# A change to a kernel

A Trainium2 kernel in Tile for eight cores. Each change is traced through the code before it is run; then its result is given, and at the end why.

## The inputs

From the reference program:

~~~python
kernel_name = 'mk_decoder_preln_d1_seqx_r8_0d26a7'
~~~

The reference program's inputs, by name, type and shape, before any split over the cores:

~~~text
x: bfloat16 [4, 256, 256]
ctx_1024: bfloat16 [4, 256, 128]
L0_attn_q_w: bfloat16 [256, 256]
L0_attn_q_b: bfloat16 [256]
L0_attn_k_w: bfloat16 [256, 256]
L0_attn_k_b: bfloat16 [256]
L0_attn_v_w: bfloat16 [256, 256]
L0_attn_v_b: bfloat16 [256]
L0_attn_o_w: bfloat16 [256, 256]
L0_attn_o_b: bfloat16 [256]
L0_xattn_Wq: bfloat16 [128, 128]
L0_xattn_bq: bfloat16 [128]
L0_xattn_Wk: bfloat16 [128, 128]
L0_xattn_bk: bfloat16 [128]
L0_ffn_W1: bfloat16 [1024, 256]
L0_ffn_W2: bfloat16 [256, 1024]
L0_ffn_W3: bfloat16 [1024, 256]
~~~

## The kernel

This version passes the check below.

~~~python
import ml_dtypes
import numpy as np
import concourse.bass as bass
from concourse import mybir
BF = mybir.dt.bfloat16
F32 = mybir.dt.float32
ALU = mybir.AluOpType
ACT = mybir.ActivationFunctionType
AX = mybir.AxisListType
ENG = mybir.EngineType
CORES = ("core_a", "core_b", "hbm")
def input_shard_spec():
    return {
        "x": (("core_a", "core_b"), None, None),
        "ctx_1024": (("core_a", "core_b"), None, None),
        "L0_ffn_W1": (CORES, None),
        "L0_ffn_W3": (CORES, None),
        "L0_ffn_W2": (CORES, None),
    }
def _hadamard(n):
    h = np.ones((1, 1), np.float32)
    while h.shape[0] < n:
        h = np.block([[h, h], [h, -h]])
    return h
def _signs():
    h8 = _hadamard(8)
    s = np.zeros((32, 4, 2, 8, 32), np.float32)
    for d in range(32):
        for jj in range(4):
            for jl in range(2):
                s[d, jj, jl, :, d] = h8[:, 2 * jj + jl]
    return s.reshape(128, 512)
def kernel(tc, ins, outs):
    nc = tc.nc
    out = outs[0]
    bf = ml_dtypes.bfloat16
    c1_np = np.concatenate([np.eye(128), np.kron(np.eye(8), np.ones((16, 16)))], axis=1).astype(bf)
    c2_np = np.concatenate([_hadamard(128) / 32.0, _signs()], axis=1).astype(bf)
    c3_np = np.zeros((128, 2, 257), np.float32)
    for m in range(2):
        c3_np[:, m, m * 128 : (m + 1) * 128] = np.eye(128)
    c3_np[:, :, 0:256] -= 1.0 / 256
    c3_np[:, :, 256] = 1.0 / 256
    c1_dram = nc.inline_tensor(c1_np, name="c1")
    c2_dram = nc.inline_tensor(c2_np, name="c2")
    c3_dram = nc.inline_tensor(c3_np.astype(bf), name="c3")
    V, S, T, G = nc.vector, nc.scalar, nc.tensor, nc.gpsimd
    def row(ap):
        return ap.rearrange("(a d) -> a d", a=1)
    with (
        tc.sbuf_pool(name="sb", bufs=1) as sb,
        tc.psum_pool(name="pm", bufs=4) as p_m,
        tc.psum_pool(name="pw", bufs=2) as p_w,
        tc.psum_pool(name="pe", bufs=1) as p_e,
        tc.psum_pool(name="pf", bufs=1) as p_f,
        tc.manual_schedule(engines={ENG.PE, ENG.Activation, ENG.DVE, ENG.Pool}),
    ):
        def ps(pool, shape, dtype=F32):
            return pool.tile(shape, dtype, name="bank", tag="bank")
        def tile(name, shape, dtype=BF):
            return sb.tile(shape, dtype, name=name)
        w13a = tile("w13a", [128, 8, 2, 2, 128])
        w2a = tile("w2a", [128, 8, 256])
        every = tile("every", [128, 8, 256])
        xb = tile("xb", [128, 2, 256])
        wkT = tile("wkT", [128, 2, 256])
        wvT = tile("wvT", [128, 2, 256])
        wqT = tile("wqT", [128, 2, 256])
        won = tile("won", [128, 2, 256])
        c1 = tile("c1s", [128, 256])
        c2 = tile("c2s", [128, 640])
        cx = tile("cx", [128, 2, 128])
        wxq = tile("wxq", [128, 128])
        wxk = tile("wxk", [128, 128])
        cI = tile("cI", [128, 2, 257])
        w13s = tile("w13s", [128, 2, 2, 128])
        w2n = tile("w2n", [128, 256])
        def wrows(ap):
            return ap.rearrange("(c p) i -> p c i", p=128)
        SP = nc.sync
        half = T.snap(T.partition_id() % 2)
        SP.dma_start(out=xb[:], in_=ins["x"][0].rearrange("(h p) d -> p h d", p=128))
        S.dma_start(out=c1[:], in_=c1_dram[:, :])
        SP.dma_start(out=cx[:], in_=ins["ctx_1024"][0].rearrange("(h p) c -> p h c", p=128))
        SP.dma_start_transpose(out=wkT[:], in_=ins["L0_attn_k_w"][:, :])
        SP.dma_start_transpose(out=wqT[:], in_=ins["L0_attn_q_w"][:, :])
        SP.dma_start_transpose(out=wvT[:], in_=ins["L0_attn_v_w"][:, :])
        SP.dma_start_transpose(out=w13s[:, 0], in_=ins["L0_ffn_W1"][:, :])
        SP.dma_start_transpose(out=w13s[:, 1], in_=ins["L0_ffn_W3"][:, :])
        ident, mask = c1[:, 0:128], c1[:, 128:256]
        had, sgn = c2[:, 0:128], c2[:, 128:640].rearrange("p (l f) -> p l f", l=2)
        S.preload_act_table_set("natural_log_exp_and_others")
        S.dma_start(out=won[:], in_=wrows(ins["L0_attn_o_w"]))
        dum = tile("dum", [128, 256])
        kb = tile("kb", [128, 256])
        vb = tile("vb", [128, 256])
        qb = tile("qb", [128, 256])
        ob = tile("ob", [128, 256])
        obcol = tile("obcol", [128, 2])
        nmean = tile("nmean", [128, 257])
        bq = tile("bq", [128, 1])
        ones2 = tile("ones2", [128, 128])
        sd = tile("sd", [128, 2, 128])
        sdT = tile("sdT", [128, 2, 128])
        onec = tile("onec", [128, 1])
        vext = tile("vext", [128, 2, 2, 129])
        for z in (dum, kb, qb, vb, ob):
            V.memset(z[:], 0.0)
            if z is kb or z is qb:
                V.memset(z[0:2, :], 1.0)
        V.memset(ones2[:], 0.0)
        V.memset(ones2[0:2, :], 1.0)
        V.memset(sd[:], 0.0)
        V.memset(nmean[:, 0:256], -1.0 / 256)
        V.memset(nmean[:, 256:257], 1.0 / 256)
        V.memset(onec[:], 1.0 / 256)
        V.memset(vext[:, :, :, 128:129], 1.0)
        G.dma_start(out=wxq[:], in_=ins["L0_xattn_Wq"][:, :])
        G.dma_start(out=wxk[:], in_=ins["L0_xattn_Wk"][:, :])
        G.dma_start(out=kb[0:1, :], in_=row(ins["L0_attn_k_b"]))
        G.dma_start(out=bq[:], in_=ins["L0_xattn_bq"].rearrange("(d a) -> d a", a=1))
        G.dma_start(out=ob[0:1, :], in_=row(ins["L0_attn_o_b"]))
        G.dma_start(out=qb[0:1, :], in_=row(ins["L0_attn_q_b"]))
        G.dma_start(out=obcol[:], in_=ins["L0_attn_o_b"].rearrange("(j d) -> d j", d=128))
        G.dma_start(out=vb[0:1, :], in_=row(ins["L0_attn_v_b"]))
        G.dma_start(out=w2n[:], in_=ins["L0_ffn_W2"].rearrange("d (j f) -> (d j) f", j=4))
        G.dma_start(out=c2[:], in_=c2_dram[:, :])
        G.dma_start(out=cI[:], in_=c3_dram[:, :, :])
        pdum = ps(p_f, [128, 256])
        def warm(n):
            for _ in range(n):
                T.matmul(pdum[:], dum[:, 0:128], dum[:], start=True, stop=True)
        warm(10)
        st = tile("st", [128, 2, 6], F32)
        mv = tile("mv", [128, 2, 2], F32)
        lnv = tile("lnv", [128, 2], F32)
        rs = tile("rs", [128, 2], F32)
        xc = tile("xc", [128, 2, 256])
        xr = tile("xr", [128, 2, 256])
        xcT = tile("xcT", [128, 2, 2, 128])
        dg = tile("dg", [128, 2, 128])
        ctxT = tile("ctxT", [128, 256])
        mm_ = tile("mm", [128, 128])
        u_ = tile("u", [128, 1], F32)
        rT = tile("rT", [128, 256])
        woT = tile("woT", [128, 2, 256])
        woTc = tile("woTc", [128, 2, 257])
        def t_weight(pool, src):
            p_ = ps(pool, [128, 2, 256], BF)
            for c in range(2):
                for j in range(2):
                    T.transpose(p_[:, c, j * 128 : (j + 1) * 128], src[:, j, c * 128 : (c + 1) * 128], ident)
            return p_
        for h in range(2):
            V.bn_stats(out=st[:, h, :], in_=xb[:, h, :])
        for h in range(2):
            V.bn_aggr(out=mv[:, h, :], in_=st[:, h, :])
            V.tensor_scalar(out=xc[:, h, :], in0=xb[:, h, :], scalar1=mv[:, h, 0:1], scalar2=None, op0=ALU.subtract)
        pxT = [None, None]
        def t_x(h):
            pxT[h] = ps(p_m, [128, 2, 128], BF)
            for c in range(2):
                T.transpose(pxT[h][:, c, :], xc[:, h, c * 128 : (c + 1) * 128], ident)
            V.tensor_copy(out=xcT[:, h], in_=pxT[h][:])
        G.tensor_tensor(out=xr[:], in0=xb[:], in1=xc[:], op=ALU.subtract)
        S.activation(out=lnv[:], in_=mv[:, :, 1], func=ACT.Ln, bias=1e-5)
        S.activation(out=sd[:, :, 0:2], in_=lnv[:].unsqueeze(2).to_broadcast([128, 2, 2]), func=ACT.Exp, scale=0.5)
        S.activation(out=rs[:], in_=lnv[:], func=ACT.Exp, scale=-0.5)
        t_x(0)
        t_x(1)
        pcx = ps(p_w, [128, 256], BF)
        for h in range(2):
            T.transpose(pcx[:, h * 128 : (h + 1) * 128], cx[:, h, :], ident)
        S.copy(out=ctxT[:], in_=pcx[:])
        psd = ps(p_w, [128, 2, 128], BF)
        for h in range(2):
            T.transpose(psd[:, h, :], sd[:, h, :], ident)
        V.tensor_copy(out=sdT[:], in_=psd[:])
        nrs = tile("nrs", [128, 2], F32)
        V.tensor_scalar(out=nrs[:], in0=rs[:], scalar1=-1.0, scalar2=None, op0=ALU.mult)
        for h in range(2):
            V.tensor_scalar(out=dg[:, h, :], in0=ident, scalar1=rs[:, h : h + 1], scalar2=None, op0=ALU.mult)
        kp = tile("kp", [128, 2, 256])
        ek = tile("ek", [128, 2, 256], F32)
        xqT = tile("xqT", [128, 2, 128])
        qp = tile("qp", [128, 2, 128])
        eq = tile("eq", [128, 2, 128], F32)
        pkv = []
        def k_mm(h):
            p_ = ps(p_m, [128, 256])
            pkv.append(p_)
            for c in range(2):
                T.matmul(p_[:], xcT[:, h, c, :], wkT[:, c, :], start=(c == 0), stop=False)
            if h == 0:
                k_mm_bias(0)
        def k_mm_bias(h):
            T.matmul(pkv[h][:], sdT[:, h, :], kb[:], start=False, stop=True)
        def v_mm(pool, h):
            p_ = ps(pool, [128, 256])
            for c in range(2):
                T.matmul(p_[:], xcT[:, h, c, :], wvT[:, c, :], start=(c == 0), stop=False)
            T.matmul(p_[:], sdT[:, h, :], vb[:], start=False, stop=True)
            return p_
        def k_relu(h):
            S.activation(out=ek[:, h, :], in_=pkv[h][:], func=ACT.Relu, scale=nrs[:, h : h + 1], bias=1.0)
        def k_exp(h):
            S.activation(out=ek[:, h, :], in_=ek[:, h, :], func=ACT.Exp, scale=-1.0)
        def k_max(h):
            V.scalar_tensor_tensor(out=kp[:, h, :], in0=pkv[h][:], scalar=rs[:, h : h + 1], in1=ek[:, h, :], op0=ALU.mult, op1=ALU.max)
        def v_out(h, p_):
            S.activation(
                out=vext[:, h, :, 0:128], in_=p_[:].rearrange("p (c e) -> p c e", c=2), func=ACT.Copy, scale=rs[:, h : h + 1]
            )
        xcf, dgf = xc[:].rearrange("p h d -> p (h d)"), dg[:].rearrange("p h t -> p (h t)")
        mx = tile("mx", [128, 2], F32)
        sm = tile("sm", [128, 2], F32)
        pr = tile("pr", [128, 2, 256])
        dgs = tile("dgs", [128, 2, 257])
        aT = tile("aT", [128, 2, 257])
        wos = tile("wos", [128, 2], F32)
        def e_exp(m):
            S.activation(out=pr[:, m, :], in_=pen[:, m, :], func=ACT.Exp, bias=mx[:, m : m + 1], accum_out=sm[:, m : m + 1])
        def e_diag(m):
            V.reciprocal(out=sm[:, m : m + 1], in_=sm[:, m : m + 1])
            V.tensor_scalar(out=dgs[:, m, :], in0=cI[:, m, :], scalar1=sm[:, m : m + 1], scalar2=None, op0=ALU.mult)
        k_mm(0)
        k_relu(0)
        pM = ps(p_e, [128, 129])
        T.matmul(pM[:, 0:128], wxq[:], wxk[:], start=True, stop=True)
        T.matmul(pM[:, 128:129], wxk[:], bq[:], start=True, stop=True)
        S.copy(out=mm_[:], in_=pM[:, 0:128])
        k_mm(1)
        pxq = ps(p_w, [128, 2, 128])
        for c in range(2):
            T.matmul(pxq[:, c, :], xcf[:, bass.ds(half * 256 + c * 128, 128)], dgf[:, bass.ds(half * 128, 128)], start=True, stop=True)
        k_mm_bias(1)
        V.tensor_copy(out=xqT[:], in_=pxq[:])
        pwo = t_weight(p_w, won)
        V.tensor_copy(out=woT[:], in_=pwo[:])
        V.tensor_copy(out=u_[:], in_=pM[:, 128:129])
        k_relu(1)
        k_exp(0)
        pR = ps(p_w, [128, 258])
        T.matmul(pR[:, 0:256], mm_[:], ctxT[:], start=True, stop=True)
        for c in range(2):
            for j in range(2):
                T.matmul(pR[:, 256 + c : 257 + c], won[:, j, c * 128 : (c + 1) * 128], onec[:], start=(j == 0), stop=(j == 1))
        k_exp(1)
        V.tensor_copy(out=wos[:], in_=pR[:, 256:258])
        V.tensor_copy(out=woTc[:, :, 256], in_=pR[:, 256:258])
        V.tensor_scalar(out=rT[:], in0=pR[:, 0:256], scalar1=u_[:], scalar2=None, op0=ALU.add)
        for c in range(2):
            G.tensor_scalar(out=woTc[:, c, 0:256], in0=woT[:, c, :], scalar1=wos[:, c : c + 1], scalar2=None, op0=ALU.subtract)
        cc_ctx = tc.collective(
            replica_groups=[list(range(8))], shared_outs=[w13a[:], w2a[:], every[:]], sems=6
        )
        cc = cc_ctx.__enter__()
        inc13 = cc.remote_dma_broadcast_einops(
            w13a[:].rearrange("p r w c h -> p r (w c h)"), w13s[:].rearrange("p w c h -> p (w c h)"),
            remote_sem=cc.sems[0], repeat="R p f -> S p R f",
        )
        k_max(0)
        pq = ps(p_m, [128, 2, 128])
        for j in range(2):
            T.matmul(pq[:, j, :], qb[:, j * 128 : (j + 1) * 128], ones2[:], start=True, stop=False)
            for c in range(2):
                T.matmul(pq[:, j, :], wqT[:, c, j * 128 : (j + 1) * 128], xqT[:, c, :], start=False, stop=(c == 1))
        S.activation(out=eq[:], in_=pq[:], func=ACT.Relu, scale=-1.0, bias=1.0)
        pv0 = v_mm(p_m, 0)
        v_out(0, pv0)
        pv1 = v_mm(p_w, 1)
        v_out(1, pv1)
        pen = ps(p_e, [128, 2, 256])
        for m in range(2):
            T.matmul(pen[:, m, :], rT[:, m * 128 : (m + 1) * 128], ctxT[:], start=True, stop=True)
        w2u = tile("w2u", [128, 256])
        w2s = tile("w2s", [128, 256])
        pu = ps(p_w, [128, 256])
        for l in range(2):
            T.matmul(pu[:], w2n[:, l * 128 : (l + 1) * 128], sgn[:, l, :], start=(l == 0), stop=(l == 1))
        S.activation(out=eq[:], in_=eq[:], func=ACT.Exp, scale=-1.0)
        S.copy(out=w2u[:], in_=pu[:])
        k_max(1)
        V.tensor_reduce(out=mx[:], in_=pen[:], axis=AX.X, op=ALU.max, negate=True)
        e_exp(0)
        e_exp(1)
        kvbd = tile("kvbd", [128, 2, 128])
        kz = tile("kz", [128, 2, 128])
        an = tile("an", [128, 2, 128])
        ksum = tile("ksum", [128, 2], F32)
        rz = tile("rz", [128, 2, 128], F32)
        pk = ps(p_m, [128, 2, 129])
        for c in range(2):
            for h in range(2):
                T.matmul(pk[:, c, :], kp[:, h, c * 128 : (c + 1) * 128], vext[:, h, c, :], start=(h == 0), stop=(h == 1))
        V.tensor_copy(out=ksum[:], in_=pk[:, :, 128])
        V.tensor_tensor(out=qp[:], in0=eq[:], in1=pq[:], op=ALU.max)
        for c in range(2):
            V.tensor_scalar(out=kz[:, c, :], in0=mask, scalar1=ksum[:, c : c + 1], scalar2=None, op0=ALU.mult)
        V.tensor_tensor(out=kvbd[:], in0=pk[:, :, 0:128], in1=mask.unsqueeze(1).to_broadcast([128, 2, 128]), op=ALU.mult)
        p1 = ps(p_m, [128, 257])
        for c in range(2):
            T.matmul(p1[:], obcol[:, c : c + 1].to_broadcast([128, 128]), nmean[:], start=(c == 0), stop=False)
        T.matmul(p1[:, 0:256], ident, xcf[:, bass.ds(half * 256, 256)], start=False, stop=False)
        T.matmul(p1[:, 0:256], ones2[:], ob[:], start=False, stop=False)
        pz = ps(p_m, [128, 2, 128])
        for c in range(2):
            T.matmul(pz[:, c, :], kz[:, c, :], qp[:, c, :], start=True, stop=True)
        p1T = ps(p_m, [128, 2, 128])
        for j in range(2):
            T.matmul(p1T[:, j, :], xcf[:, bass.ds(half * 256 + j * 128, 128)], ident, start=(j == 0), stop=False)
            T.matmul(p1T[:, j, :], ob[:, j * 128 : (j + 1) * 128], ones2[:], start=False, stop=False)
            for c in range(2):
                T.matmul(p1T[:, j, :], nmean[:, 0:128], obcol[:, c : c + 1].to_broadcast([128, 128]), start=False, stop=False)
        pa = ps(p_m, [128, 2, 128])
        for c in range(2):
            T.matmul(pa[:, c, :], kvbd[:, c, :], qp[:, c, :], start=True, stop=True)
        pv2 = ps(p_w, [128, 256])
        T.matmul(pv2[:], had, w2u[:], start=True, stop=True)
        S.activation(out=rz[:], in_=pz[:], func=ACT.Ln, bias=1e-6)
        S.activation(out=rz[:], in_=rz[:], func=ACT.Exp, scale=-1.0)
        S.copy(out=w2s[:], in_=pv2[:])
        inc2 = cc.remote_dma_broadcast_einops(w2a[:], w2s[:], remote_sem=cc.sems[1], repeat="R p f -> S p R f")
        e_diag(0)
        e_diag(1)
        pat = []
        for n in range(2):
            pat.append(ps((p_e, p_w)[n], [128, 257]))
            for m in range(2):
                T.matmul(pat[n][:], pr[:, m, n * 128 : (n + 1) * 128], dgs[:, m, :], start=(m == 0), stop=(m == 1))
        V.tensor_tensor(out=an[:], in0=pa[:], in1=rz[:], op=ALU.mult)
        for c in range(2):
            T.matmul(p1[:], an[:, c, :], woTc[:, c, :], start=False, stop=(c == 1))
        for j in range(2):
            for c in range(2):
                T.matmul(p1T[:, j, :], woTc[:, c, j * 128 : (j + 1) * 128], an[:, c, :], start=False, stop=(j == 1 and c == 1))
        x1T = tile("x1T", [128, 2, 128])
        x1 = tile("x1", [128, 257], F32)
        st2 = tile("st2", [128, 6], F32)
        mv2 = tile("mv2", [128, 2], F32)
        rs2 = tile("rs2", [128, 1], F32)
        m2 = tile("m2", [128, 1], F32)
        S.copy(out=aT[:, 0, :], in_=pat[0][:])
        V.tensor_copy(out=aT[:, 1, :], in_=pat[1][:])
        V.bn_stats(out=st2[:], in_=p1[:, 0:256])
        S.copy(out=x1T[:], in_=p1T[:])
        V.bn_aggr(out=mv2[:], in_=st2[:])
        S.activation(out=rs2[:], in_=mv2[:, 1:2], func=ACT.Ln, bias=1e-5)
        S.activation(out=rs2[:], in_=rs2[:], func=ACT.Exp, scale=-0.5)
        V.tensor_copy(out=x1[:], in_=p1[:])
        p_x = ps(p_w, [128, 256])
        T.matmul(p_x[:], ident, xr[:].rearrange("p h d -> p (h d)")[:, bass.ds(half * 256, 256)], start=True, stop=True)
        py = ps(p_m, [128, 257])
        for c in range(2):
            T.matmul(py[:], x1T[:, c, :], aT[:, c, :], start=(c == 0), stop=(c == 1))
        x2 = tile("x2", [128, 256])
        x2r = tile("x2r", [128, 256], F32)
        V.scalar_tensor_tensor(out=x2[:], in0=py[:, 0:256], scalar=rs2[:], in1=x1[:, 0:256], op0=ALU.mult, op1=ALU.add)
        st3 = tile("st3", [128, 6], F32)
        mv3 = tile("mv3", [128, 2], F32)
        rs3 = tile("rs3", [128, 1], F32)
        rs3b = tile("rs3b", [128, 1])
        x2T = tile("x2T", [128, 2, 128])
        x3T = tile("x3T", [128, 2, 128])
        warm(4)
        p3 = ps(p_e, [128, 2, 128], BF)
        for c in range(2):
            T.transpose(p3[:, c, :], x2[:, c * 128 : (c + 1) * 128], ident)
        S.copy(out=x2T[:], in_=p3[:])
        V.bn_stats(out=st3[:], in_=x2[:])
        V.bn_aggr(out=mv3[:], in_=st3[:])
        S.activation(out=rs3[:], in_=mv3[:, 1:2], func=ACT.Ln, bias=1e-5)
        S.activation(out=rs3b[:], in_=rs3[:], func=ACT.Exp, scale=-0.5)
        S.preload_act_table_set("silu_and_others")
        V.scalar_tensor_tensor(out=m2[:], in0=py[:, 256:257], scalar=rs2[:], in1=x1[:, 256:257], op0=ALU.mult, op1=ALU.add)
        V.scalar_tensor_tensor(out=x2r[:], in0=p_x[:], scalar=m2[:], in1=x2[:], op0=ALU.add, op1=ALU.add)
        cc.wait_inc(cc.sems[0], inc13, acquire=[w13a[:]])
        cc.wait_inc(cc.sems[1], inc2, acquire=[w2a[:]])
        gs = tile("gs", [128, 8, 128])
        hT = tile("hT", [128, 8, 128])
        def up(dst, w, j, src):
            for c in range(2):
                T.matmul(dst, w13a[:, j, w, c, :], src[:, c, :], start=(c == 0), stop=(c == 1))
        pl = [ps(p_w, [128, 4, 128]) for _ in range(2)]
        for j in range(3):
            up(pl[j // 4][:, j % 4, :], 1, j, x2T)
        prs = ps(p_e, [128, 128])
        T.matmul(prs[:], rs3b[:].to_broadcast([128, 128]), ident, start=True, stop=True)
        V.tensor_tensor(out=x3T[:], in0=x2T[:], in1=prs[:].unsqueeze(1).to_broadcast([128, 2, 128]), op=ALU.mult)
        V.tensor_copy(out=rs3[:], in_=rs3b[:])
        for j in range(3, 8):
            up(pl[j // 4][:, j % 4, :], 1, j, x2T)
        ls = tile("ls", [128, 6, 128])
        V.tensor_copy(out=ls[:, 0:4, :], in_=pl[0][:])
        V.tensor_copy(out=ls[:, 4:6, :], in_=pl[1][:, 0:2, :])
        pf = ps(p_f, [128, 256])
        def down(j):
            T.matmul(
                pf[:].rearrange("p (r d) -> p r d", r=8), hT[:, j, :], w2a[:, :, j * 32 : (j + 1) * 32],
                start=(j == 0), stop=(j == 7),
            )
        for b, n in ((0, 2), (2, 2), (4, 2), (6, 1), (7, 1)):
            pg = ps(p_m if b < 7 else p_e, [128, n, 128])
            for i in range(n):
                up(pg[:, i, :], 0, b + i, x3T)
            S.activation(out=gs[:, b : b + n, :], in_=pg[:], func=ACT.Silu)
            V.tensor_tensor(
                out=hT[:, b : b + n, :], in0=ls[:, b : b + n, :] if b < 6 else pl[1][:, b - 4 : b - 4 + n, :],
                in1=gs[:, b : b + n, :], op=ALU.mult,
            )
        for j in range(8):
            down(j)
        xf = tile("xf", [128, 256])
        V.scalar_tensor_tensor(out=xf[:], in0=pf[:], scalar=rs3[:], in1=x2r[:], op0=ALU.mult, op1=ALU.add)
        pieces = [slice(0, 16), slice(16, 53), slice(53, 90), slice(90, 128)]
        incs = [
            cc.remote_dma_broadcast_einops(every[p], xf[p], remote_sem=cc.sems[2 + k], repeat="R p f -> S p R f")
            for k, p in enumerate(pieces)
        ]
        for k, p in enumerate(pieces):
            cc.wait_inc(cc.sems[2 + k], incs[k], acquire=[every[p]])
        cc_ctx.__exit__(None, None, None)
        for k, p in enumerate(pieces):
            SP.dma_start(out=out.rearrange("b (h p) d -> p (b h) d", p=128)[p], in_=every[p])
~~~

## The check

Each version is built for the chip and then run in the instruction-level simulator with its race detector on. The run must end, and the outputs must be finite and agree with the reference within bounds. A version can fail by a data race, a semaphore race, a deadlock, NaN or inf, wrong values, a read of memory that it has not written, or a refusal by the build. The simulator fills memory that was never written with NaN and refuses most reads of bytes that still belong to an earlier tile. Tile gives a tile its slot at its first write; tiles of one tag take their slots in the order in which the code first writes them, while other ready work may be reordered; a deadlock over slots is found when the kernel is built.

## Change 1, to the kernel above

~~~diff
--- before.py
+++ after.py
@@ -75,22 +75,20 @@
         cI = tile("cI", [128, 2, 257])
         w13s = tile("w13s", [128, 2, 2, 128])
         w2n = tile("w2n", [128, 256])
-        def wrows(ap):
-            return ap.rearrange("(c p) i -> p c i", p=128)
         SP = nc.sync
         half = T.snap(T.partition_id() % 2)
         SP.dma_start(out=xb[:], in_=ins["x"][0].rearrange("(h p) d -> p h d", p=128))
         S.dma_start(out=c1[:], in_=c1_dram[:, :])
         SP.dma_start(out=cx[:], in_=ins["ctx_1024"][0].rearrange("(h p) c -> p h c", p=128))
         SP.dma_start_transpose(out=wkT[:], in_=ins["L0_attn_k_w"][:, :])
+        SP.dma_start_transpose(out=wvT[:], in_=ins["L0_attn_v_w"][:, :])
         SP.dma_start_transpose(out=wqT[:], in_=ins["L0_attn_q_w"][:, :])
-        SP.dma_start_transpose(out=wvT[:], in_=ins["L0_attn_v_w"][:, :])
         SP.dma_start_transpose(out=w13s[:, 0], in_=ins["L0_ffn_W1"][:, :])
         SP.dma_start_transpose(out=w13s[:, 1], in_=ins["L0_ffn_W3"][:, :])
         ident, mask = c1[:, 0:128], c1[:, 128:256]
         had, sgn = c2[:, 0:128], c2[:, 128:640].rearrange("p (l f) -> p l f", l=2)
         S.preload_act_table_set("natural_log_exp_and_others")
-        S.dma_start(out=won[:], in_=wrows(ins["L0_attn_o_w"]))
+        S.dma_start(out=won[:], in_=ins["L0_attn_o_w"].rearrange("(c p) i -> p c i", p=128))
         dum = tile("dum", [128, 256])
         kb = tile("kb", [128, 256])
         vb = tile("vb", [128, 256])
@@ -100,32 +98,27 @@
         nmean = tile("nmean", [128, 257])
         bq = tile("bq", [128, 1])
         ones2 = tile("ones2", [128, 128])
-        sd = tile("sd", [128, 2, 128])
-        sdT = tile("sdT", [128, 2, 128])
-        onec = tile("onec", [128, 1])
         vext = tile("vext", [128, 2, 2, 129])
-        for z in (dum, kb, qb, vb, ob):
+        for z in (dum, kb, vb, qb, ob):
             V.memset(z[:], 0.0)
             if z is kb or z is qb:
                 V.memset(z[0:2, :], 1.0)
         V.memset(ones2[:], 0.0)
         V.memset(ones2[0:2, :], 1.0)
-        V.memset(sd[:], 0.0)
         V.memset(nmean[:, 0:256], -1.0 / 256)
         V.memset(nmean[:, 256:257], 1.0 / 256)
-        V.memset(onec[:], 1.0 / 256)
         V.memset(vext[:, :, :, 128:129], 1.0)
         G.dma_start(out=wxq[:], in_=ins["L0_xattn_Wq"][:, :])
         G.dma_start(out=wxk[:], in_=ins["L0_xattn_Wk"][:, :])
+        G.dma_start(out=bq[:], in_=ins["L0_xattn_bq"].rearrange("(d a) -> d a", a=1))
         G.dma_start(out=kb[0:1, :], in_=row(ins["L0_attn_k_b"]))
-        G.dma_start(out=bq[:], in_=ins["L0_xattn_bq"].rearrange("(d a) -> d a", a=1))
+        G.dma_start(out=vb[0:1, :], in_=row(ins["L0_attn_v_b"]))
+        G.dma_start(out=qb[0:1, :], in_=row(ins["L0_attn_q_b"]))
+        G.dma_start(out=cI[:], in_=c3_dram[:, :, :])
         G.dma_start(out=ob[0:1, :], in_=row(ins["L0_attn_o_b"]))
-        G.dma_start(out=qb[0:1, :], in_=row(ins["L0_attn_q_b"]))
         G.dma_start(out=obcol[:], in_=ins["L0_attn_o_b"].rearrange("(j d) -> d j", d=128))
-        G.dma_start(out=vb[0:1, :], in_=row(ins["L0_attn_v_b"]))
         G.dma_start(out=w2n[:], in_=ins["L0_ffn_W2"].rearrange("d (j f) -> (d j) f", j=4))
         G.dma_start(out=c2[:], in_=c2_dram[:, :])
-        G.dma_start(out=cI[:], in_=c3_dram[:, :, :])
         pdum = ps(p_f, [128, 256])
         def warm(n):
             for _ in range(n):
@@ -133,124 +126,96 @@
         warm(10)
         st = tile("st", [128, 2, 6], F32)
         mv = tile("mv", [128, 2, 2], F32)
-        lnv = tile("lnv", [128, 2], F32)
         rs = tile("rs", [128, 2], F32)
-        xc = tile("xc", [128, 2, 256])
-        xr = tile("xr", [128, 2, 256])
-        xcT = tile("xcT", [128, 2, 2, 128])
-        dg = tile("dg", [128, 2, 128])
+        xn = tile("xn", [128, 2, 256])
+        xc = tile("xc", [128, 2, 257])
+        xnT = tile("xnT", [128, 2, 2, 128])
         ctxT = tile("ctxT", [128, 256])
         mm_ = tile("mm", [128, 128])
         u_ = tile("u", [128, 1], F32)
         rT = tile("rT", [128, 256])
-        woT = tile("woT", [128, 2, 256])
         woTc = tile("woTc", [128, 2, 257])
-        def t_weight(pool, src):
-            p_ = ps(pool, [128, 2, 256], BF)
-            for c in range(2):
-                for j in range(2):
-                    T.transpose(p_[:, c, j * 128 : (j + 1) * 128], src[:, j, c * 128 : (c + 1) * 128], ident)
-            return p_
-        for h in range(2):
-            V.bn_stats(out=st[:, h, :], in_=xb[:, h, :])
-        for h in range(2):
-            V.bn_aggr(out=mv[:, h, :], in_=st[:, h, :])
-            V.tensor_scalar(out=xc[:, h, :], in0=xb[:, h, :], scalar1=mv[:, h, 0:1], scalar2=None, op0=ALU.subtract)
-        pxT = [None, None]
-        def t_x(h):
-            pxT[h] = ps(p_m, [128, 2, 128], BF)
-            for c in range(2):
-                T.transpose(pxT[h][:, c, :], xc[:, h, c * 128 : (c + 1) * 128], ident)
-            V.tensor_copy(out=xcT[:, h], in_=pxT[h][:])
-        G.tensor_tensor(out=xr[:], in0=xb[:], in1=xc[:], op=ALU.subtract)
-        S.activation(out=lnv[:], in_=mv[:, :, 1], func=ACT.Ln, bias=1e-5)
-        S.activation(out=sd[:, :, 0:2], in_=lnv[:].unsqueeze(2).to_broadcast([128, 2, 2]), func=ACT.Exp, scale=0.5)
-        S.activation(out=rs[:], in_=lnv[:], func=ACT.Exp, scale=-0.5)
-        t_x(0)
-        t_x(1)
-        pcx = ps(p_w, [128, 256], BF)
-        for h in range(2):
-            T.transpose(pcx[:, h * 128 : (h + 1) * 128], cx[:, h, :], ident)
-        S.copy(out=ctxT[:], in_=pcx[:])
-        psd = ps(p_w, [128, 2, 128], BF)
-        for h in range(2):
-            T.transpose(psd[:, h, :], sd[:, h, :], ident)
-        V.tensor_copy(out=sdT[:], in_=psd[:])
-        nrs = tile("nrs", [128, 2], F32)
-        V.tensor_scalar(out=nrs[:], in0=rs[:], scalar1=-1.0, scalar2=None, op0=ALU.mult)
-        for h in range(2):
-            V.tensor_scalar(out=dg[:, h, :], in0=ident, scalar1=rs[:, h : h + 1], scalar2=None, op0=ALU.mult)
         kp = tile("kp", [128, 2, 256])
         ek = tile("ek", [128, 2, 256], F32)
-        xqT = tile("xqT", [128, 2, 128])
         qp = tile("qp", [128, 2, 128])
         eq = tile("eq", [128, 2, 128], F32)
-        pkv = []
-        def k_mm(h):
-            p_ = ps(p_m, [128, 256])
-            pkv.append(p_)
-            for c in range(2):
-                T.matmul(p_[:], xcT[:, h, c, :], wkT[:, c, :], start=(c == 0), stop=False)
-            if h == 0:
-                k_mm_bias(0)
-        def k_mm_bias(h):
-            T.matmul(pkv[h][:], sdT[:, h, :], kb[:], start=False, stop=True)
-        def v_mm(pool, h):
-            p_ = ps(pool, [128, 256])
-            for c in range(2):
-                T.matmul(p_[:], xcT[:, h, c, :], wvT[:, c, :], start=(c == 0), stop=False)
-            T.matmul(p_[:], sdT[:, h, :], vb[:], start=False, stop=True)
-            return p_
-        def k_relu(h):
-            S.activation(out=ek[:, h, :], in_=pkv[h][:], func=ACT.Relu, scale=nrs[:, h : h + 1], bias=1.0)
-        def k_exp(h):
-            S.activation(out=ek[:, h, :], in_=ek[:, h, :], func=ACT.Exp, scale=-1.0)
-        def k_max(h):
-            V.scalar_tensor_tensor(out=kp[:, h, :], in0=pkv[h][:], scalar=rs[:, h : h + 1], in1=ek[:, h, :], op0=ALU.mult, op1=ALU.max)
-        def v_out(h, p_):
-            S.activation(
-                out=vext[:, h, :, 0:128], in_=p_[:].rearrange("p (c e) -> p c e", c=2), func=ACT.Copy, scale=rs[:, h : h + 1]
-            )
-        xcf, dgf = xc[:].rearrange("p h d -> p (h d)"), dg[:].rearrange("p h t -> p (h t)")
         mx = tile("mx", [128, 2], F32)
         sm = tile("sm", [128, 2], F32)
         pr = tile("pr", [128, 2, 256])
         dgs = tile("dgs", [128, 2, 257])
         aT = tile("aT", [128, 2, 257])
-        wos = tile("wos", [128, 2], F32)
-        def e_exp(m):
+        def rstd1(h):
+            S.activation(out=rs[:, h : h + 1], in_=mv[:, h, 1:2], func=ACT.Ln, bias=1e-5)
+            S.activation(out=rs[:, h : h + 1], in_=rs[:, h : h + 1], func=ACT.Exp, scale=-0.5)
+        def norm(h):
+            V.tensor_scalar(
+                out=xn[:, h, :], in0=xb[:, h, :], scalar1=mv[:, h, 0:1], scalar2=rs[:, h : h + 1],
+                op0=ALU.subtract, op1=ALU.mult,
+            )
+        def t_x(h):
+            p_ = ps(p_m, [128, 2, 128], BF)
+            for c in range(2):
+                T.transpose(p_[:, c, :], xn[:, h, c * 128 : (c + 1) * 128], ident)
+            V.tensor_copy(out=xnT[:, h], in_=p_[:])
+        for h in range(2):
+            V.bn_stats(out=st[:, h, :], in_=xb[:, h, :])
+            V.bn_aggr(out=mv[:, h, :], in_=st[:, h, :])
+            rstd1(h)
+        pcx = ps(p_w, [128, 256], BF)
+        for h in range(2):
+            T.transpose(pcx[:, h * 128 : (h + 1) * 128], cx[:, h, :], ident)
+        S.copy(out=ctxT[:], in_=pcx[:])
+        pM = ps(p_e, [128, 129])
+        norm(0)
+        norm(1)
+        t_x(0)
+        t_x(1)
+        T.matmul(pM[:, 0:128], wxq[:], wxk[:], start=True, stop=True)
+        S.copy(out=mm_[:], in_=pM[:, 0:128])
+        def proj(p_, h, w, bias):
+            for c in range(2):
+                T.matmul(p_[:], xnT[:, h, c, :], w[:, c, :], start=(c == 0), stop=False)
+            T.matmul(p_[:], ones2[:], bias[:], start=False, stop=True)
+        def elu_exp(e, p):
+            S.activation(out=e, in_=p, func=ACT.Exp, bias=-1.0)
+        def elu_max(o, e, p):
+            V.scalar_tensor_tensor(out=o, in0=e, scalar=1.0, in1=p, op0=ALU.min, op1=ALU.max)
+        pk_ = [ps(p_m, [128, 256]) for _ in range(2)]
+        proj(pk_[0], 0, wkT, kb)
+        elu_exp(ek[:, 0, :], pk_[0][:])
+        T.matmul(pM[:, 128:129], wxk[:], bq[:], start=True, stop=True)
+        V.tensor_copy(out=u_[:], in_=pM[:, 128:129])
+        pR = ps(p_w, [128, 256])
+        T.matmul(pR[:], mm_[:], ctxT[:], start=True, stop=True)
+        proj(pk_[1], 1, wkT, kb)
+        elu_exp(ek[:, 1, :], pk_[1][:])
+        V.tensor_scalar(out=rT[:], in0=pR[:], scalar1=u_[:], scalar2=None, op0=ALU.add)
+        elu_max(kp[:, 0, :], ek[:, 0, :], pk_[0][:])
+        for h in range(2):
+            pv = ps(p_m, [128, 256])
+            proj(pv, h, wvT, vb)
+            S.copy(out=vext[:, h, :, 0:128], in_=pv[:].rearrange("p (c e) -> p c e", c=2))
+        pen = ps(p_e, [128, 2, 256])
+        for m in range(2):
+            T.matmul(pen[:, m, :], rT[:, m * 128 : (m + 1) * 128], ctxT[:], start=True, stop=True)
+        elu_max(kp[:, 1, :], ek[:, 1, :], pk_[1][:])
+        V.tensor_reduce(out=mx[:], in_=pen[:], axis=AX.X, op=ALU.max, negate=True)
+        pq = ps(p_m, [128, 2, 128])
+        xnTf = xnT[:].rearrange("p h c t -> p (h c t)")
+        for j in range(2):
+            T.matmul(pq[:, j, :], qb[:, j * 128 : (j + 1) * 128], ones2[:], start=True, stop=False)
+            for c in range(2):
+                T.matmul(
+                    pq[:, j, :], wqT[:, c, j * 128 : (j + 1) * 128], xnTf[:, bass.ds(half * 256 + c * 128, 128)],
+                    start=False, stop=(c == 1),
+                )
+        elu_exp(eq[:], pq[:])
+        elu_max(qp[:], eq[:], pq[:])
+        for m in range(2):
             S.activation(out=pr[:, m, :], in_=pen[:, m, :], func=ACT.Exp, bias=mx[:, m : m + 1], accum_out=sm[:, m : m + 1])
-        def e_diag(m):
-            V.reciprocal(out=sm[:, m : m + 1], in_=sm[:, m : m + 1])
-            V.tensor_scalar(out=dgs[:, m, :], in0=cI[:, m, :], scalar1=sm[:, m : m + 1], scalar2=None, op0=ALU.mult)
-        k_mm(0)
-        k_relu(0)
-        pM = ps(p_e, [128, 129])
-        T.matmul(pM[:, 0:128], wxq[:], wxk[:], start=True, stop=True)
-        T.matmul(pM[:, 128:129], wxk[:], bq[:], start=True, stop=True)
-        S.copy(out=mm_[:], in_=pM[:, 0:128])
-        k_mm(1)
-        pxq = ps(p_w, [128, 2, 128])
-        for c in range(2):
-            T.matmul(pxq[:, c, :], xcf[:, bass.ds(half * 256 + c * 128, 128)], dgf[:, bass.ds(half * 128, 128)], start=True, stop=True)
-        k_mm_bias(1)
-        V.tensor_copy(out=xqT[:], in_=pxq[:])
-        pwo = t_weight(p_w, won)
-        V.tensor_copy(out=woT[:], in_=pwo[:])
-        V.tensor_copy(out=u_[:], in_=pM[:, 128:129])
-        k_relu(1)
-        k_exp(0)
-        pR = ps(p_w, [128, 258])
-        T.matmul(pR[:, 0:256], mm_[:], ctxT[:], start=True, stop=True)
-        for c in range(2):
-            for j in range(2):
-                T.matmul(pR[:, 256 + c : 257 + c], won[:, j, c * 128 : (c + 1) * 128], onec[:], start=(j == 0), stop=(j == 1))
-        k_exp(1)
-        V.tensor_copy(out=wos[:], in_=pR[:, 256:258])
-        V.tensor_copy(out=woTc[:, :, 256], in_=pR[:, 256:258])
-        V.tensor_scalar(out=rT[:], in0=pR[:, 0:256], scalar1=u_[:], scalar2=None, op0=ALU.add)
-        for c in range(2):
-            G.tensor_scalar(out=woTc[:, c, 0:256], in0=woT[:, c, :], scalar1=wos[:, c : c + 1], scalar2=None, op0=ALU.subtract)
+        for h in range(2):
+            G.tensor_scalar(out=xc[:, h, 0:256], in0=xb[:, h, :], scalar1=mv[:, h, 0:1], scalar2=None, op0=ALU.subtract)
+        G.tensor_copy(out=xc[:, :, 256], in_=mv[:, :, 0])
         cc_ctx = tc.collective(
             replica_groups=[list(range(8))], shared_outs=[w13a[:], w2a[:], every[:]], sems=6
         )
@@ -259,70 +224,59 @@
             w13a[:].rearrange("p r w c h -> p r (w c h)"), w13s[:].rearrange("p w c h -> p (w c h)"),
             remote_sem=cc.sems[0], repeat="R p f -> S p R f",
         )
-        k_max(0)
-        pq = ps(p_m, [128, 2, 128])
-        for j in range(2):
-            T.matmul(pq[:, j, :], qb[:, j * 128 : (j + 1) * 128], ones2[:], start=True, stop=False)
-            for c in range(2):
-                T.matmul(pq[:, j, :], wqT[:, c, j * 128 : (j + 1) * 128], xqT[:, c, :], start=False, stop=(c == 1))
-        S.activation(out=eq[:], in_=pq[:], func=ACT.Relu, scale=-1.0, bias=1.0)
-        pv0 = v_mm(p_m, 0)
-        v_out(0, pv0)
-        pv1 = v_mm(p_w, 1)
-        v_out(1, pv1)
-        pen = ps(p_e, [128, 2, 256])
-        for m in range(2):
-            T.matmul(pen[:, m, :], rT[:, m * 128 : (m + 1) * 128], ctxT[:], start=True, stop=True)
-        w2u = tile("w2u", [128, 256])
-        w2s = tile("w2s", [128, 256])
-        pu = ps(p_w, [128, 256])
-        for l in range(2):
-            T.matmul(pu[:], w2n[:, l * 128 : (l + 1) * 128], sgn[:, l, :], start=(l == 0), stop=(l == 1))
-        S.activation(out=eq[:], in_=eq[:], func=ACT.Exp, scale=-1.0)
-        S.copy(out=w2u[:], in_=pu[:])
-        k_max(1)
-        V.tensor_reduce(out=mx[:], in_=pen[:], axis=AX.X, op=ALU.max, negate=True)
-        e_exp(0)
-        e_exp(1)
         kvbd = tile("kvbd", [128, 2, 128])
         kz = tile("kz", [128, 2, 128])
         an = tile("an", [128, 2, 128])
         ksum = tile("ksum", [128, 2], F32)
         rz = tile("rz", [128, 2, 128], F32)
+        w2u = tile("w2u", [128, 256])
+        w2s = tile("w2s", [128, 256])
         pk = ps(p_m, [128, 2, 129])
         for c in range(2):
             for h in range(2):
                 T.matmul(pk[:, c, :], kp[:, h, c * 128 : (c + 1) * 128], vext[:, h, c, :], start=(h == 0), stop=(h == 1))
         V.tensor_copy(out=ksum[:], in_=pk[:, :, 128])
-        V.tensor_tensor(out=qp[:], in0=eq[:], in1=pq[:], op=ALU.max)
         for c in range(2):
             V.tensor_scalar(out=kz[:, c, :], in0=mask, scalar1=ksum[:, c : c + 1], scalar2=None, op0=ALU.mult)
         V.tensor_tensor(out=kvbd[:], in0=pk[:, :, 0:128], in1=mask.unsqueeze(1).to_broadcast([128, 2, 128]), op=ALU.mult)
+        xcf = xc[:].rearrange("p h d -> p (h d)")
         p1 = ps(p_m, [128, 257])
         for c in range(2):
             T.matmul(p1[:], obcol[:, c : c + 1].to_broadcast([128, 128]), nmean[:], start=(c == 0), stop=False)
-        T.matmul(p1[:, 0:256], ident, xcf[:, bass.ds(half * 256, 256)], start=False, stop=False)
+        T.matmul(p1[:], ident, xcf[:, bass.ds(half * 257, 257)], start=False, stop=False)
         T.matmul(p1[:, 0:256], ones2[:], ob[:], start=False, stop=False)
         pz = ps(p_m, [128, 2, 128])
         for c in range(2):
             T.matmul(pz[:, c, :], kz[:, c, :], qp[:, c, :], start=True, stop=True)
+        S.activation(out=rz[:], in_=pz[:], func=ACT.Ln, bias=1e-6)
+        S.activation(out=rz[:], in_=rz[:], func=ACT.Exp, scale=-1.0)
         p1T = ps(p_m, [128, 2, 128])
         for j in range(2):
-            T.matmul(p1T[:, j, :], xcf[:, bass.ds(half * 256 + j * 128, 128)], ident, start=(j == 0), stop=False)
+            T.matmul(p1T[:, j, :], xcf[:, bass.ds(half * 257 + j * 128, 128)], ident, start=(j == 0), stop=False)
             T.matmul(p1T[:, j, :], ob[:, j * 128 : (j + 1) * 128], ones2[:], start=False, stop=False)
             for c in range(2):
                 T.matmul(p1T[:, j, :], nmean[:, 0:128], obcol[:, c : c + 1].to_broadcast([128, 128]), start=False, stop=False)
         pa = ps(p_m, [128, 2, 128])
         for c in range(2):
             T.matmul(pa[:, c, :], kvbd[:, c, :], qp[:, c, :], start=True, stop=True)
+        for c in range(2):
+            pwo = ps(p_w, [128, 257])
+            for j in range(2):
+                T.matmul(pwo[:], won[:, j, c * 128 : (c + 1) * 128], cI[:, j, :], start=(j == 0), stop=(j == 1))
+            (S.copy, V.tensor_copy)[c](out=woTc[:, c, :], in_=pwo[:])
+        def e_diag(m):
+            V.reciprocal(out=sm[:, m : m + 1], in_=sm[:, m : m + 1])
+            V.tensor_scalar(out=dgs[:, m, :], in0=cI[:, m, :], scalar1=sm[:, m : m + 1], scalar2=None, op0=ALU.mult)
+        e_diag(0)
+        e_diag(1)
+        pu = ps(p_w, [128, 256])
+        for l in range(2):
+            T.matmul(pu[:], w2n[:, l * 128 : (l + 1) * 128], sgn[:, l, :], start=(l == 0), stop=(l == 1))
+        S.copy(out=w2u[:], in_=pu[:])
         pv2 = ps(p_w, [128, 256])
         T.matmul(pv2[:], had, w2u[:], start=True, stop=True)
-        S.activation(out=rz[:], in_=pz[:], func=ACT.Ln, bias=1e-6)
-        S.activation(out=rz[:], in_=rz[:], func=ACT.Exp, scale=-1.0)
         S.copy(out=w2s[:], in_=pv2[:])
         inc2 = cc.remote_dma_broadcast_einops(w2a[:], w2s[:], remote_sem=cc.sems[1], repeat="R p f -> S p R f")
-        e_diag(0)
-        e_diag(1)
         pat = []
         for n in range(2):
             pat.append(ps((p_e, p_w)[n], [128, 257]))
@@ -348,9 +302,7 @@
         S.activation(out=rs2[:], in_=mv2[:, 1:2], func=ACT.Ln, bias=1e-5)
         S.activation(out=rs2[:], in_=rs2[:], func=ACT.Exp, scale=-0.5)
         V.tensor_copy(out=x1[:], in_=p1[:])
-        p_x = ps(p_w, [128, 256])
-        T.matmul(p_x[:], ident, xr[:].rearrange("p h d -> p (h d)")[:, bass.ds(half * 256, 256)], start=True, stop=True)
-        py = ps(p_m, [128, 257])
+        py = ps(p_w, [128, 257])
         for c in range(2):
             T.matmul(py[:], x1T[:, c, :], aT[:, c, :], start=(c == 0), stop=(c == 1))
         x2 = tile("x2", [128, 256])
@@ -373,7 +325,7 @@
         S.activation(out=rs3b[:], in_=rs3[:], func=ACT.Exp, scale=-0.5)
         S.preload_act_table_set("silu_and_others")
         V.scalar_tensor_tensor(out=m2[:], in0=py[:, 256:257], scalar=rs2[:], in1=x1[:, 256:257], op0=ALU.mult, op1=ALU.add)
-        V.scalar_tensor_tensor(out=x2r[:], in0=p_x[:], scalar=m2[:], in1=x2[:], op0=ALU.add, op1=ALU.add)
+        G.tensor_scalar(out=x2r[:], in0=x2[:], scalar1=m2[:], scalar2=None, op0=ALU.add)
         cc.wait_inc(cc.sems[0], inc13, acquire=[w13a[:]])
         cc.wait_inc(cc.sems[1], inc2, acquire=[w2a[:]])
         gs = tile("gs", [128, 8, 128])
~~~

### Trace

Step 1. Hunks in order.
- DMA block: `wvT` goes before `wqT`; the `won` pattern is inlined.
- Constants: `sd`, `sdT` and `onec` go; the memset order and the G load order change, with `cI` earlier.
- Front end: `xn` and `xnT` replace `xcT`; `xc` grows to [128, 2, 257]; `lnv`, `xr`, `dg`, `woT`, `wos` and `nrs` go. K and V are rebuilt through `proj`, and K and Q through `elu_exp` and `elu_max`.
- The V, Q and `pen` work moves before the collective is entered.
- `woTc` comes from matmuls against `cI`; the `pu`/`pv2` chain moves later.
- `p_x` goes, `py` moves from `p_m` to `p_w`, and `x2r` moves to G.

Step 2. Are removed names still used? `wrows` had one user, now inlined. `xr` was used by `p_x` only. `woT`, `wos` and `onec` served the old `woTc`. `nrs`, `sdT`, `dgf` and `xqT` served the old projections. In the unchanged tail, `an`, `rz`, `pa`, `dgs`, `pr`, `woTc`, `obcol`, `nmean`, `ob`, `x1T`, `aT` and `m2` are all defined. No name dangles.

Step 3. Bias rows. `ones2` has ones in rows 0 and 1 and zeros below. `kb` is zero, rows 0:2 are set to 1, then row 0 is loaded by `kb[0:1, :]`. The matmul of `ones2` with `kb` gives b + 1 for every token. `vb` has row 0 only, giving b. `qb` as stationary against `ones2` gives b + 1 by feature. So `pk_` and `pq` hold p = k + 1. The memset and the load overlap in bytes, so Tile orders them; the new order of `(dum, kb, vb, qb, ob)` does not alter that.

Step 4. Feature map. The old form was max(k + 1, exp(-relu(-k))). The new `func=ACT.Exp, bias=-1.0` gives exp(p - 1) = exp(k). `op0=ALU.min, op1=ALU.max` with scalar 1.0 gives max(min(exp(k), 1), k + 1), which is the same function. Could exp overflow on the way? `xn` is normalised and k is a modest projection, so exp stays finite. `in0` is SBUF and `in1` is PSUM: one PSUM tensor input, which is within the limit of the Trainium skill's PSUM page. The immediate bias is a new value, but `bias=1e-5` and `bias=1.0` already take that form; whether the builder accepts -1.0 is not printed, and no printed line sets it apart.

Step 5. Q indices. `xnTf` flattens (h, c, t) with strides 256, 128 and 1. For half = 0, c = 0, 1 the starts are 0 and 128; for half = 1 they are 256 and 384, ending at 512, the row length. Both `t_x` calls write every column through `xnT[:, h]`. `norm` reads `mv[:, h, 0:1]` and `rs`, written by `bn_aggr` and `rstd1`. DVE does both aggregates before `norm(0)`, while ACT needs only `mv`, so neither engine waits in a ring.

Step 6. `xc` columns. G writes `xc[:, h, 0:256]` and then column 256 of both halves from `mv[:, :, 0]`. All 514 columns have a writer. `bass.ds(half * 257, 257)` covers 0..256 or 257..513. In `p1T`, half = 1, j = 1 covers 385..512. The odd element start is 514 bytes, which bf16 alignment permits. G touches only SBUF here. These two G instructions write disjoint columns and neither reads the other's output, so the skill's warning about Q7 cores is not met inside the pair.

Step 7. Does the mean survive losing `p_x`? Column 256 of `p1` now holds mean(x) + mean(ob) + mean of the attention projection. `m2` is `py` column 256 times `rs2` plus that, and `x2r` = `x2` + `m2`. The old sum added `xr`, which was x minus the rounded `xc`. The new one loses only the bf16 rounding of `xc` and rounds the mean to bf16. The operands were already rounded elsewhere to bf16, so the change is a few thousandths. The mean is not counted twice, since `p1[:, 0:256]` stays centred.

Step 8. `woTc`. For input feature i, `pwo` sums Wo[o, i] times `cI`[o, n] over j = 0, 1. Columns 0..255 give Wo[n, i] minus the mean over o, and column 256 gives the mean. 255/256 is exact in bf16. Each `pwo` takes 257 × 4 = 1028 bytes, under 2048. `(S.copy, V.tensor_copy)[c]` writes both rows of `woTc` in full before the `an` matmuls.

Step 9. Written bits. `pM` is started twice in one bank: columns 0:128 finish, `mm_` is read, then column 128 starts. The second start clears bits, not data, and nothing more accumulates into 0:128. In `pq`, j = 0 closes before j = 1 starts. In `p1T` only j = 0 starts; j = 1 finds clear bits and overwrites, then all add. In `p1`, the 257-wide start precedes the new 257-wide add, so column 256 is already marked.

Step 10. `p_m`, four slots, first writes in order: tx0, tx1, pk_0, pk_1, pv0, pv1, pq, pk, p1, pz, p1T, pa, then four pg. The `pv0` and `pv1` tiles need the tx tiles, freed by the `xnT` copies. `pq` needs pk_0, freed by `elu_max` 0. On DVE that follows `rT`, which needs `pR`, earlier on PE than pv0. `pk` needs pk_1, freed by `elu_max` 1. p1 and pz need the pv tiles, freed by the `vext` copies on ACT; p1T needs pq, freed by the `qp` write; pa needs pk, freed by `kvbd`. Each freeing operation depends only on earlier PE work. The pg tiles replace p1, pz, p1T and pa, all read by then.

Step 11. `p_w`, two slots: pcx, pR, pwo0, pwo1, pu, pv2, pat1, py, pl0, pl1. pwo0 follows `ctxT`; pwo1 follows `rT`; pu follows ACT's copy of pwo0; pv2 follows DVE's copy of pwo1, placed before `e_diag`. pat1 follows `w2u`; py follows `w2s`; pl0 follows the `aT` copy; pl1 follows `m2`, the last reader of py, which DVE runs before `x3T`. `p_e` goes pM, pen, pat0, p3, prs, pg: `u_` frees pM before `rT` feeds pen, and both `pr` activations on ACT precede pat0's use of them. No cycle arises.

Step 12. Engine queues. ACT runs `elu_exp(eq)` before the `pr` activations; `pq` on PE needs `xnT`, `wqT`, `qb`, `ones2` and its slot, so ACT advances. `rz` on ACT waits for pz, whose `kz` comes from DVE after `qp`; `qp` needs `eq`, already done. G runs `x2r` after issuing both broadcasts; `x2` and `m2` come from DVE, which does not depend on a later G operation. The final broadcasts follow `xf`, which follows `x2r`.

Step 13. Collective. `inc13`, `inc2` and the six semaphores keep their indices and waits. Both sources are finished tiles: `w13s` from the two transposes, `w2s` from ACT. The swap of `wvT` and `wqT` stays on the SP queue; Tile orders transposes against remote sends, and each reader waits for its own tile.

Step 14. No fault was reached. The riskiest new access is the 257-wide dynamic read of `xcf`, closed by `G.tensor_copy(out=xc[:, :, 256], in_=mv[:, :, 0])`, which fills the column that makes the row complete. What remains open is the numerical margin of step 7 and the -1.0 bias. The forecast is that the version passes.

Verdict before the run: it passes the check (chance of passing: 88 in 100).

### Result

The version produced NaN or inf.

~~~text
concourse.bass_interp.WorkerFailure: Worker process crashed during simulation: 1 (exit code 1), 2 (exit code 1)
Worker 1 raised bass_rust.NonfiniteError: dt.float32@bank_259_set:[[256, 128], [1, 256]]_acted has 13 nonfinite elements, 0.0396728515625%
(The other workers' errors are in this exception's `raised`, and on stderr.)
~~~

## Trying a fix

Worker 1 reports 13 nonfinite values in a float32 pattern of 128 by 256 (13/32768 is the printed percentage) named after a `bank` tile; `_acted` likely means the result of an activation. Workers 1 and 2 crashed; the other worker's error is not printed. The likely site is `elu_exp` on `pk_` or `pq`. The change made it `func=ACT.Exp, bias=-1.0` on p = k + 1, so it evaluates exp(k) before `elu_max` clips it with min 1. Above k of about 88.7 that leaves float32. Step 4 assumed a modest k, but layer norm bounds `xn`, not its product with the weights. A repair must bound the exponent before Exp. Relu of 1 - p, then Exp of its negative, stays within 0 and 1. Mending `elu_exp` covers both K halves and Q; the `pr` Exp already subtracts its row maximum.

~~~diff
--- before.py
+++ after.py
@@ -178,5 +178,6 @@
             T.matmul(p_[:], ones2[:], bias[:], start=False, stop=True)
         def elu_exp(e, p):
-            S.activation(out=e, in_=p, func=ACT.Exp, bias=-1.0)
+            S.activation(out=e, in_=p, func=ACT.Relu, scale=-1.0, bias=1.0)
+            S.activation(out=e, in_=e, func=ACT.Exp, scale=-1.0)
         def elu_max(o, e, p):
             V.scalar_tensor_tensor(out=o, in0=e, scalar=1.0, in1=p, op0=ALU.min, op1=ALU.max)
~~~

For positive k the Relu gives 0 and Exp gives 1, so `elu_max` returns k + 1; for negative k it returns the larger of exp(k) and k + 1. No overflow remains. Three ACT instructions are added, all in forms the passing kernel used, with no new tile and no new wait on a later operation. The remaining risk is a fault that the NaN hid, chiefly the rounding of `xn`, or of `xc` without `xr`. Chance of passing: 84 in 100.

The patched version passed the check.

The run bears out the overflow in `elu_exp`; the patched version was not run on a chip. It tested one hunk, so it does not show whether `pk_` or `pq` overflowed. The patch cures the fault by bounding the exponent before Exp. It gives up the single-activation form of the map at its three calls and adds no other order. The `op0=ALU.min` with 1.0 in `elu_max` is now redundant but harmless.

## Why change 1 failed

The rule that decides the case comes from the message: the simulator stops the run when an activation gives a nonfinite value. A clamp in a later DVE instruction, such as `op0=ALU.min`, comes after that check. Before the change, `k_relu` followed by `k_exp`, and the same pair on `eq`, kept the argument of Exp at or below zero.

On a chip only the checker objects: where exp overflows to +Inf, the code's min(inf, 1.0) gives 1 before the max, so `kp` and `qp` stay finite (not run).

The trace in hindsight. Step 4 went wrong. It asked whether exp could overflow and closed with "`xn` is normalised and k is a modest projection, so exp stays finite". No printed line bounds `wkT` or `wqT`, on which the projections depend.

The removed code held the warning in its Relu before each Exp of the feature map. Algebraic equality of the two maps was checked; the range of the intermediate value was not.

Recounted, the slot, index and bank steps (5, 6, 9, 10, 11) hold, except that the "two G instructions" of step 6 are three, since the `G.tensor_scalar` runs once for each h; its conclusion stands. Step 7's estimate of the rounding was not derived from printed values, but the patched version keeps that path and passed. Step 14 left the -1.0 bias open as a question, and the run got past the build with it.

To carry over. When a change reorders a clamp and an exp, bound the exp's argument from the code, not from an assumed input scale; a min placed after the exp does not keep the intermediate finite for a checker that inspects every activation result.
